# A change to a kernel

A Trainium2 kernel in raw Bass. Each change is traced through the code before it is run; then its result is given, and at the end why.

## The inputs

From the reference program:

~~~python
kernel_name = 'mk_seq_preln_d2_jaxref_r8_4b84d8'
~~~

The reference program's inputs, by name, type and shape:

~~~text
L0_attn_in_features: float32 [16, 256, 128]
L0_attn_Wq: float32 [128, 128]
L0_attn_Wk: float32 [128, 128]
L0_attn_Wv: float32 [128, 128]
L0_attn_Wo: float32 [128, 128]
L0_ffn_router_w: float32 [128, 8]
L0_ffn_router_b: float32 [8]
L0_ffn_w1: float32 [8, 128, 512]
L0_ffn_b1: float32 [8, 512]
L0_ffn_w2: float32 [8, 512, 128]
L0_ffn_b2: float32 [8, 128]
L1_attn_wq: float32 [64, 128]
L1_attn_wk: float32 [64, 128]
L1_attn_wv: float32 [64, 128]
L1_attn_wo: float32 [128, 64]
L1_ffn_w_gate: float32 [128, 8]
L1_ffn_b_gate: float32 [8]
L1_ffn_W1: float32 [8, 128, 512]
L1_ffn_b1: float32 [8, 512]
L1_ffn_W2: float32 [8, 512, 128]
L1_ffn_b2: float32 [8, 128]
~~~

## The kernel

This version passes the check below. Parts that the changes do not touch are left out, as marked.

~~~python
import concourse.bass as bass
from concourse import mybir
from concourse.alu_op_type import AluOpType as ALU
from contextlib import ExitStack
F32 = mybir.dt.float32
BF16 = mybir.dt.bfloat16
I32 = mybir.dt.int32
ACT = mybir.ActivationFunctionType
AX = mybir.AxisListType
P = 128
NSEQ, S, D = 16, 256, 128
TPS = S // P
NT = NSEQ * TPS
# ... lines 14 to 24 left out
def load_inputs(nc, t, dram):
    with ExitStack() as ctx:
# ... lines 27 to 32 left out
        def _(sp):
# ... lines 34 to 43 left out
            for name in ("b2r0", "b2r1"):
                sp.dma_start(t[name][:].rearrange("p e d -> p (e d)"), dram[name].to_broadcast([P, E * D])).then_inc(loaded, 16)
# ... lines 46 to 49 left out
        def _(pool):
            nc.gpsimd.memset(t["ident"][:], 0.0).then_inc(iota_base, 1)
# ... lines 52 to 55 left out
            for name in ("ident", "identb"):
# ... lines 57 to 78 left out
            nc.vector.tensor_copy(t["before"][:], t["tri"][:, 0:P])
            nc.vector.tensor_copy(t["onesb"][:], t["tri"][:, P:2 * P])
def norm_scales(nc, t):
    with ExitStack() as ctx:
        step = ctx.enter_context(nc.semaphore("norm_step"))
# ... lines 84 to 89 left out
        def _(dve):
# ... lines 91 to 98 left out
            nc.vector.scalar_tensor_tensor(out=tmp[:, 3, :], in0=tmp[:, 1, :], scalar=1.0 / D, in1=tmp[:, 2, :],
# ... lines 100 to 106 left out
def causal_attention(nc, t, scratch):
# ... lines 108 to 111 left out
    with ExitStack() as ctx:
        def sb(name, shape, dt):
            return ctx.enter_context(nc.sbuf_tensor(name, shape, dt))
        def sem(name):
            return ctx.enter_context(nc.semaphore(name))
        xn = sb("xn", [P, TPS, D], F32)
        xnT = [sb(f"xnT{i}", [D, S], F32) for i in range(2)]
        parts = sb("parts", [P, 2, NPART, S], BF16)
        resid = sb("resid", [P, 2, S], F32)
        mx = sb("mx", [P, TPS, H], F32)
        mres = sb("mres", [P, TPS, H], F32)
        mpad = sb("mpad", [P, TPS, P], BF16)
        mparts = mpad[:, :, 0:NPART * H].rearrange("p s (a h) -> p s a h", h=H)
        mT = sb("mT", [NPART * H, S], BF16)
        pT = [sb(f"pT{u}", [P, 3 * 512], F32) for u in range(NQ)]
        oT = [sb(f"oT{i}", [P, NQ, S], F32) for i in range(2)]
        rcp = sb("rcp", [P, TPS, H], F32)
        on = sb("on", [P, TPS, D], F32)
        onT = sb("onT", [D, S], F32)
        qst, kst, vaug = t["qst"], t["kst"], t["vaug"]
        ident, identb = t["ident"], t["identb"]
# ... lines 133 to 136 left out
        xn_ready, xnT_done, xnT_ready = sem("xn_ready"), sem("xnT_done"), sem("xnT_ready")
        qk_done, part1_ready, resid_ready = sem("qk_done"), sem("part1_ready"), sem("resid_ready")
        part2_ready, parts_ready = sem("part2_ready"), sem("parts_ready")
        parts_stored = [sem(f"parts_stored{i}") for i in range(2)]
        stack_loaded = [sem(f"stack_loaded{i}") for i in range(NB)]
        def transfers(c, r, n, k):
            return (c + (n - r)) * (k * 16 // n)
        unit_done, unit_reduced = sem("unit_done"), sem("unit_reduced")
        msplit, mparts_ready = sem("msplit"), sem("mparts_ready")
        mT_done, mT_ready, mrows_loaded = sem("mT_done"), sem("mT_ready"), sem("mrows_loaded")
        v_done, v_ready = sem("v_done"), sem("v_ready")
        scores_done, probs_ready, av_done, oT_ready = sem("scores_done"), sem("probs_ready"), sem("av_done"), sem("oT_ready")
        o_done, rcp_ready, on_ready = sem("o_done"), sem("rcp_ready"), sem("on_ready")
        onT_done, onT_ready, out_done, x_added = sem("onT_done"), sem("onT_ready"), sem("out_done"), sem("x_added")
        stats_done = sem("stats_done")
# ... lines 152 to 154 left out
        def run(eng, body, prologue, tail):
# ... lines 156 to 158 left out
            with eng.Fori(0, (NSEQ - 4) // NB) as i:
                for k in range(2, 2 + NB):
                    body(i * NB + k, k % NB)
            body(NSEQ - 2, (NSEQ - 2) % NB, s1=False)
            body(NSEQ - 1, (NSEQ - 1) % NB, s1=False, s2=False)
            tail(NSEQ - 1, (NSEQ - 1) % NB)
        @block.tensor
        def _(pe):
            def transpose_x(c, r, reduced):
# ... lines 168 to 172 left out
                for s in range(TPS):
                    last = nc.tensor.transpose(max_ps[:, 0, s * P:(s + 1) * P], xn[:, s, :], ident[:])
# ... lines 175 to 260 left out
            def transpose_o(c, r):
# ... lines 262 to 266 left out
                for s in range(TPS):
                    for u in range(NQ):
                        last = nc.tensor.transpose(mix_ps[:, s, u * P:(u + 1) * P], oT[r % 2][:, u, s * P:(s + 1) * P], ident[:])
                last.then_inc(o_done, 1)
            def t_v(c):
                return c + 2 if not isinstance(c, int) else min(c + 2, NSEQ)
            def transpose_on(c):
                pe.wait_ge(on_ready, c + 1)
                for s in range(TPS):
                    last = nc.tensor.transpose(mix_ps[:, 0, s * P:(s + 1) * P], on[:, s, :], ident[:])
# ... lines 277 to 291 left out
            def body(b, r, s1=True, s2=True, s4=True):
                before, after, later = (r - 1) % NB, (r + 1) % NB, (r + 2) % NB
                seen = b + 3 if s1 else NSEQ
# ... lines 295 to 343 left out
        def _(act):
            def copy_xT(c, r):
# ... lines 346 to 350 left out
                nc.scalar.copy(xnT[r % 2][:], max_ps[:, 0, 0:S]).then_inc(xnT_ready, 1)
            def first_part(c, r):
# ... lines 353 to 355 left out
                nc.scalar.copy(parts[:, :, 0, :], max_ps[:, 1, :].rearrange("p (w s) -> p w s", w=2)).then_inc(part1_ready, 1)
            def copy_mT(c, r):
# ... lines 358 to 360 left out
                nc.scalar.copy(mT[:], max_ps[:, 0, :].bitcast(BF16)[0:NPART * H, 0:S]).then_inc(mT_ready, 1)
# ... lines 362 to 371 left out
            def copy_onT(c):
# ... lines 373 to 375 left out
                nc.scalar.copy(onT[:], mix_ps[:, 0, 0:S]).then_inc(onT_ready, 1)
# ... lines 377 to 496 left out
                    take_v(b + 1, (r + 1) % NB)
                if s4:
                    add_x(b - 1)
            def tail(b, r):
                take_oT(b, r, 1)
                normalise_o(b)
                add_x(b)
            run(dve, body, prologue, tail)
        @block.gpsimd
        def _(pool):
            def other_parts(c):
                pool.wait_ge(part2_ready, c + 1)
                nc.gpsimd.tensor_tensor(parts[:, :, 2, :], resid[:], parts[:, :, 1, :],
                                        ALU.subtract).then_inc(parts_ready, 1)
            def prologue():
                other_parts(0)
                other_parts(1)
            def body(b, r, s1=True, s2=True, s4=True):
                if s1:
                    other_parts(b + 2)
            run(pool, body, prologue, lambda b, r: None)
        @block.sync
        def _(sp):
            def store_parts(c, r):
                p = r % 2
                ready, readers = value(sp, c + 1), value(sp, transfers(c - 2, (r - 2) % NB, NB, LD))
                sp.wait_ge(parts_ready, ready)
                if counts(readers):
                    sp.wait_ge(stack_loaded[(r - 2) % NB], readers)
                sp.dma_start(scratch[p].rearrange("w a d h s -> (d h) (w a) s"), parts[:].rearrange("p w a s -> p (w a) s")
                             ).then_inc(parts_stored[p], 16)
            def load_stack(c, r):
                p = r % 2
                stored, read = value(sp, transfers(c, p, 2, WR)), value(sp, NQ * (c - 3))
                sp.wait_ge(parts_stored[p], stored)
                if counts(read):
                    sp.wait_ge(scores_done, read)
                for i in range(NPART):
                    rows = slice(NPART * i * DH, NPART * (i + 1) * DH)
                    sp.dma_start(kst[r][rows, :, :], scratch[p][1].rearrange("a d h s -> (a d) (h s)")).then_inc(stack_loaded[r], 16)
                for i in range(NPART):
                    for a in range(NPART):
                        rows = slice((NPART * i + a) * DH, (NPART * i + a + 1) * DH)
                        sp.dma_start(qst[r][rows, :, :], scratch[p][0, i].rearrange("d h s -> d (h s)")).then_inc(stack_loaded[r], 16)
            cleared = t["queue"].rearrange("(c p r) d -> c p (r d)", c=NSEQ, p=P)
            def clear_queue(c):
                sp.dma_start(cleared[bass.ds(c, 1), :, :].rearrange("a p f -> p (a f)"), t["nothing"][:]).then_inc(t["queue_cleared"], 16)
            def prologue():
                for c in range(2):
                    store_parts(c, c)
                    load_stack(c, c)
            def body(b, r, s1=True, s2=True, s4=True):
                if s1:
                    store_parts(b + 2, (r + 2) % NB)
                    load_stack(b + 2, (r + 2) % NB)
                clear_queue(b)
            run(sp, body, prologue, lambda b, r: None)
E, FF = 8, 512
FC = FF // P
RT = 2 * P
PK = 2 * FF + FC
NOWHERE = 1 << 20
GT = 8
CAP = NT * P
def n_tiles(slots):
    return (slots * NT * P - E) // RT + E
NCST = E + 16 + n_tiles(2) + E + E + 2
def route(nc, t, slots, w):
    NTL, J, NG = n_tiles(slots), slots * GT, NT // GT
    GH = GT // 2
    x, mean, rstd, cst, queue = t["x"], t["mean"], t["rstd"], t["cst"], t["queue"]
    o = E + 16 + n_tiles(2)
    rev, thr, tix = cst[:, 0:E], cst[:, E:E + 16], cst[:, E + 16:E + 16 + NTL]
    region, enum, seat_no = cst[:, o:o + E], cst[:, o + E:o + 2 * E], cst[:, o + 2 * E:o + 2 * E + 2]
    ones = t["tri"][:, P:2 * P]
    gates, pads, tidx = t["gates"], t["pads"], t["tidx"]
    with ExitStack() as ctx:
        def sb(name, shape, dt):
            return ctx.enter_context(nc.sbuf_tensor(f"{name}_{w}", shape, dt))
        def ps(name, shape):
# ... lines 577 to 583 stand in the diff
        cand, l2 = sb("cand", [P, GT, E], F32), sb("l2", [P, GT, E], F32)
        top, cmax = sb("top", [P, 2, NT], F32), sb("cmax", [P, GT], F32)
        gtmp, gexp = sb("gtmp", [P, 3, NT], F32), sb("gexp", [P, NT, E], F32)
        pick = sb("pick", [P, J + 1, E], BF16)
        place, posf = sb("place", [P, J, E], F32), sb("posf", [P, J], F32)
        filled = sb("filled", [P, E], F32)
        tcmp, tl, ends = sb("tcmp", [P, E, 16], F32), sb("tl", [P, E], F32), sb("ends", [P, E], F32)
        past, here = sb("past", [P, NTL, E], F32), sb("here", [P, NTL, E], F32)
        ef, first, row, left = sb("ef", [P, NTL], F32), sb("first", [P, NTL], F32), sb("row", [P, NTL], F32), sb("left", [P, NTL], F32)
        padf = sb("padf", [P, NTL, 2], F32)
# ... lines 594 to 600 stand in the diff
        block = ctx.enter_context(nc.Block())
        def over_e(a):
            return a.unsqueeze(2).to_broadcast([P, a.shape[1], E])
        @block.vector
        def _(dve):
            done = [0]
            def link(ins):
                done[0] += 1
# ... lines 609 to 617 stand in the diff
                    i = g * GT + k
                    nc.vector.tensor_scalar(xr[par][:, k, 0, 0:D], x[:, i, :], mean[:, i:i + 1], rstd[:, i:i + 1],
                                            ALU.subtract, ALU.mult).then_inc(xr_ready, 1)
            def pick_first(src, topk, k):
                link(nc.vector.reduce_max(topk, src, axis=AX.X))
                link(nc.vector.tensor_tensor(cand[:], src, over_e(topk), ALU.is_equal))
                link(nc.vector.tensor_tensor(cand[:], cand[:], rev.unsqueeze(1).to_broadcast([P, GT, E]), ALU.mult))
                link(nc.vector.reduce_max(cmax[:], cand[:], axis=AX.X))
                return nc.vector.tensor_tensor(pick[:, k * GT:(k + 1) * GT, :], cand[:], over_e(cmax[:]), ALU.is_equal)
            def choose(g):
                ts = slice(g * GT, (g + 1) * GT)
                dve.wait_ge(lg_done, g + 1)
                ins = nc.vector.tensor_tensor(lg[:, ts, :], lg_ps[g % 2][:], t[f"br{w}"][:].unsqueeze(1).to_broadcast([P, GT, E]), ALU.add)
                ins.then_inc(lg_read, 1)
                dve.wait_ge(lg_read, g + 1)
                if g >= 1:
                    dve.wait_ge(ranked, g)
                last = pick_first(lg[:, ts, :], top[:, 0, ts], 0)
                if slots == 2:
                    link(last)
                    link(nc.vector.scalar_tensor_tensor(out=l2[:], in0=pick[:, 0:GT, :], scalar=MASKED, in1=lg[:, ts, :],
                                                        op0=ALU.mult, op1=ALU.add))
                    last = pick_first(l2[:], top[:, 1, ts], 1)
                last.then_inc(picked, 1)
            def seat(g):
                ts = slice(g * GT, (g + 1) * GT)
                dve.wait_ge(ranked, g + 1)
                link(nc.vector.tensor_tensor(place[:], rank_ps[:, 0:J, :], filled[:].unsqueeze(1).to_broadcast([P, J, E]), ALU.add))
                link(nc.vector.tensor_tensor(place[:], place[:], pick[:, 0:J, :], ALU.mult))
                nc.vector.tensor_tensor(filled[:], rank_ps[:, J, :], filled[:], ALU.add).then_inc(rank_read, 1)
                link(nc.vector.reduce_sum(posf[:], place[:], axis=AX.X))
# ... lines 649 to 654 stand in the diff
            dve.wait_ge(step, done[0])
            normalise(0)
            normalise(1)
            for g in range(NG):
                choose(g)
                seat(g)
                if g + 2 < NG:
                    normalise(g + 2)
            if slots == 2:
                nc.vector.tensor_tensor(gtmp[:, 0, :], top[:, 1, :], top[:, 0, :], ALU.subtract).then_inc(gate_in, 1)
            else:
                nc.vector.tensor_tensor(gexp[:], lg[:], over_e(top[:, 0, :]), ALU.subtract).then_inc(gate_in, 1)
            link(nc.vector.tensor_tensor(ends[:], filled[:], region, ALU.subtract))
            link(nc.vector.tensor_tensor(tcmp[:], ends[:].unsqueeze(2).to_broadcast([P, E, 16]),
                                         thr.unsqueeze(1).to_broadcast([P, E, 16]), ALU.is_gt))
            link(nc.vector.reduce_sum(tl[:], tcmp[:], axis=AX.X))
            link(nc.vector.tensor_tensor_scan(ends[:], ones[:, 0:E], tl[:], 0.0, ALU.mult, ALU.add))
            link(nc.vector.tensor_tensor(past[:], ends[:].unsqueeze(1).to_broadcast([P, NTL, E]), over_e(tix), ALU.is_le))
            link(nc.vector.reduce_sum(ef[:], past[:], axis=AX.X))
            link(nc.vector.tensor_scalar(ef[:], ef[:], float(E - 1), None, ALU.min))
            nc.vector.tensor_copy(tidx[:, 0, 0:NTL], ef[:])
            link(nc.vector.tensor_tensor(past[:, :, 0:E - 1], past[:, :, 0:E - 1], tl[:, 0:E - 1].unsqueeze(1).to_broadcast([P, NTL, E - 1]), ALU.mult))
            link(nc.vector.tensor_tensor(here[:], over_e(ef[:]), enum.unsqueeze(1).to_broadcast([P, NTL, E]), ALU.is_equal))
            link(nc.vector.reduce_sum(first[:], past[:, :, 0:E - 1], axis=AX.X))
            link(nc.vector.tensor_tensor(here[:], here[:], filled[:].unsqueeze(1).to_broadcast([P, NTL, E]), ALU.mult))
            link(nc.vector.reduce_sum(left[:], here[:], axis=AX.X))
            link(nc.vector.tensor_tensor(row[:], tix, first[:], ALU.subtract))
            link(nc.vector.tensor_scalar(row[:], row[:], float(RT), None, ALU.mult))
            link(nc.vector.scalar_tensor_tensor(out=row[:], in0=ef[:], scalar=float(CAP), in1=row[:], op0=ALU.mult, op1=ALU.add))
            link(nc.vector.tensor_tensor(left[:], left[:], row[:], ALU.subtract))
            nc.vector.tensor_scalar(tidx[:, 1, 0:NTL], row[:], float(E * CAP - RT), None, ALU.min)
            link(nc.vector.tensor_tensor(padf[:], seat_no.unsqueeze(1).to_broadcast([P, NTL, 2]),
                                         left[:].unsqueeze(2).to_broadcast([P, NTL, 2]), ALU.is_ge))
            nc.vector.tensor_scalar(pads[:, 0:2 * NTL], padf[:].rearrange("p n s -> p (n s)"), float(NOWHERE), None, ALU.mult)
            dve.wait_ge(gate_exp, 1)
            if slots == 2:
                link(nc.vector.tensor_scalar(gtmp[:, 2, :], gtmp[:, 1, :], 1.0, None, ALU.add))
                link(nc.vector.reciprocal(gates[:, 0, :], gtmp[:, 2, :]))
                nc.vector.tensor_tensor(gates[:, 1, :], gtmp[:, 1, :], gates[:, 0, :], ALU.mult)
            else:
                link(nc.vector.reduce_sum(gtmp[:, 2, :], gexp[:], axis=AX.X))
                nc.vector.reciprocal(gates[:, 0, :], gtmp[:, 2, :])
        @block.scalar
        def _(act):
            for g in range(NG):
                for h in range(2):
                    n = 2 * g + h
                    act.wait_ge(xT_done, n + 1)
                    if n >= 2:
                        act.wait_ge(lg_done, g)
# ... lines 705 to 711 stand in the diff
            else:
                nc.scalar.activation(gexp[:], gexp[:], ACT.Exp).then_inc(gate_exp, 1)
        @block.tensor
        def _(pe):
            def logits(g):
                for h in range(2):
                    n = 2 * g + h
                    pe.wait_ge(xr_ready, GT * g + GH * (h + 1))
# ... lines 720 to 726 stand in the diff
                for h in range(2):
                    pe.wait_ge(xT_ready, 2 * g + h + 1)
                    for k in range(GH):
                        last = nc.tensor.matmul(lg_ps[g % 2][:, h * GH + k, :], xrT[h][:, k * P:(k + 1) * P], t[f"wr{w}"][:],
                                                start=True, stop=True)
                last.then_inc(lg_done, 1)
            def rank(g):
                pe.wait_ge(picked, g + 1)
                if g >= 1:
                    pe.wait_ge(rank_read, g)
                    pe.wait_ge(seated, g)
                nc.tensor.matmul(rank_ps[:].rearrange("p j e -> p (j e)"), t["before"][:], pick[:].rearrange("p j e -> p (j e)"),
                                 start=True, stop=False, skip_group_check=True)
                for j in range(J):
                    last = nc.tensor.matmul(rank_ps[:, j + 1:J + 1, :], t["onesb"][:],
                                            pick[:, j:j + 1, :].to_broadcast([P, J - j, E]), start=False, stop=(j == J - 1),
                                            skip_group_check=True)
                last.then_inc(ranked, 1)
            logits(0)
            for g in range(NG):
                if g + 1 < NG:
                    logits(g + 1)
                rank(g)
        @block.gpsimd
        def _(pool):
            pool.wait_ge(t["queue_cleared"], 16 * NSEQ)
            for g in range(NG):
                pool.wait_ge(xr_ready, GT * (g + 1))
                pool.wait_ge(seated, g + 1)
                for k in range(slots):
                    if k == 1:
                        pool.wait_ge(both_ready, g + 1)
# ... lines 759 to 767 stand in the diff
    with ExitStack() as ctx:
        def sb(name, shape, n=2, dt=F32):
            return [ctx.enter_context(nc.sbuf_tensor(f"{name}{i}_{w}", shape, dt)) for i in range(n)]
        def ps(name, shape):
            return ctx.enter_context(nc.psum_tensor(f"{name}_{w}", shape, F32))
        def sem(name):
            return ctx.enter_context(nc.semaphore(name))
        xt, xT, hT, yt = sb("xt", [P, 2, D + 1], 4), sb("xT", [P, RT]), sb("hT", [P, FC, RT]), sb("yt", [P, 2, D])
        b2r = t[f"b2r{w}"]
        w1, w2 = sb("w1b", [P, FF + FC]), sb("w2b", [P, FF])
        go = sb("go", [P, 2], 4, I32)
        h_ps = [ps(f"h_ps{i}", [P, 2, 512]) for i in range(2)]
        xT_ps = ps("xT_ps", [P, 512])
        y_ps = [ps(f"y_ps{i}", [P, 512]) for i in range(2)]
        xt_loaded = [sem(f"xt_loaded{i}") for i in range(4)]
        y_stored = [sem(f"y_stored{i}") for i in range(2)]
        xT_done, xT_ready, w1_ready, w2_ready = sem("xT_done"), sem("xT_ready"), sem("w1_ready"), sem("w2_ready")
        go_ready = sem("go_ready")
        h_done, hT_ready, y_done, y_ready = sem("h_done"), sem("hT_ready"), sem("y_done"), sem("y_ready")
        block = ctx.enter_context(nc.Block())
        def run(eng, body):
            for i in range(4):
                body(i, i)
            with eng.Fori(1, (NTL - 3) // 4) as i:
                for r in range(4):
                    body(i * 4 + r, r)
            for i in range(NTL - 3, NTL + 2):
                body(i, i % 4)
        def has(i):
            return not isinstance(i, int) or 0 <= i < NTL
        def gathered(i, r):
            return (i + (4 - r)) * 4
        @block.gpsimd
        def _(pool):
            last_place = pool.to_reg(slots * NT * P - 1)
            def scatter(i, par, r):
                ready = value(pool, i + 1)
                pool.wait_ge(t["packs_loaded"], 16)
                pool.wait_ge(go_ready, ready)
                pool.wait_ge(y_ready, ready)
                for s in range(2):
                    nc.gpsimd.indirect_dma_start(out=ys, out_offset=bass.IndirectOffsetOnAxis(ap=go[r][:, s:s + 1].bitcast(mybir.dt.uint32), axis=0),
                                                 in_=yt[par][:, s, :], in_offset=None, bounds_check=last_place,
                                                 oob_is_err=False).then_inc(y_stored[par], 16)
            def body(i, r):
                if has(i - 2):
                    scatter(i - 2, r % 2, (r + 2) % 4)
            run(pool, body)
            for par in range(2):
                pool.wait_ge(y_stored[par], 32 * ((NTL + 1 - par) // 2))
        @block.sync
        def _(sp):
            def load(i, r):
                row = sp.value_load(tidx[0:1, 1, bass.ds(i, 1)], min_val=0, max_val=E * CAP - RT)
                free = value(sp, i - 3)
                if counts(free):
                    sp.wait_ge(xT_done, free)
                    sp.wait_ge(go_ready, free)
                sp.dma_start(xt[r][:].rearrange("p s d -> p (s d)"),
                             queue[bass.ds(row, RT), :].rearrange("(p s) d -> p (s d)", s=2)).then_inc(xt_loaded[r], 16)
            for i in range(3):
                load(i, i)
            def body(i, r):
                if has(i + 3):
                    load(i + 3, (r + 3) % 4)
            run(sp, body)
        @block.vector
        def _(dve):
            def expert(i):
                return nc.vector.value_load(tidx[0:1, 0, bass.ds(i, 1)], min_val=0, max_val=E - 1)
            def take_go(i, r):
                dve.wait_ge(xt_loaded[r], gathered(i, r))
                if not isinstance(i, int) or i >= 4:
                    dve.wait_ge(y_stored[r % 2], (i - 2 - r % 2) * 16)
                nc.vector.tensor_tensor(go[r][:].unsqueeze(2), xt[r][:, :, D:D + 1].bitcast(I32), pads[:, bass.ds(i * 2, 2)].unsqueeze(2),
                                        ALU.bitwise_or).then_inc(go_ready, 1)
            def copy_w1(i, par):
                e = expert(i)
                if counts(i - 1):
                    dve.wait_ge(h_done, i - 1)
                if counts(i - 1):
                    dve.wait_ge(hT_ready, i - 1)
                nc.vector.tensor_copy(w1[par][:], wpack[:, bass.ds(e, 1), 0:FF + FC].rearrange("p a f -> p (a f)")).then_inc(w1_ready, 1)
            def copy_w2(i, par):
                e = expert(i)
                if counts(i - 1):
                    dve.wait_ge(y_done, i - 1)
                nc.vector.tensor_copy(w2[par][:], wpack[:, bass.ds(e, 1), FF + FC:PK].rearrange("p a f -> p (a f)")).then_inc(w2_ready, 1)
            def take_xT(i, par):
                dve.wait_ge(xT_done, i + 1)
                if counts(i - 1):
                    dve.wait_ge(h_done, i - 1)
                nc.vector.tensor_copy(xT[par][:], xT_ps[:, 0:RT]).then_inc(xT_ready, 1)
            def take_y(i, par):
                e = expert(i)
                dve.wait_ge(y_done, i + 1)
                if not isinstance(i, int) or i >= 2:
                    dve.wait_ge(y_stored[par], (i - par) * 16)
                bias = b2r[:, bass.ds(e, 1), :].to_broadcast([P, 2, D])
                nc.vector.tensor_tensor(yt[par][:], y_ps[par][:, 0:RT].rearrange("p (s d) -> p s d", d=D), bias,
                                        ALU.add).then_inc(y_ready, 1)
# ... lines 869 to 881 stand in the diff
                    copy_w2(i, par)
            run(dve, body)
        @block.scalar
        def _(act):
            def relu(i, par):
                act.wait_ge(h_done, i + 1)
                if counts(i - 1):
                    act.wait_ge(y_done, i - 1)
                for c in range(FC):
                    last = nc.scalar.activation(hT[par][:, c, :], h_ps[par][:, c // 2, (c % 2) * RT:(c % 2 + 1) * RT],
                                                ACT.Relu, bias=w1[par][:, FF + c:FF + c + 1])
                last.then_inc(hT_ready, 1)
            def body(i, r):
                par = r % 2
                if has(i):
                    relu(i, par)
            run(act, body)
        @block.tensor
        def _(pe):
            def transpose_in(i, r):
                pe.wait_ge(xt_loaded[r], gathered(i, r))
                if counts(i):
                    pe.wait_ge(xT_ready, i)
                for s in range(2):
                    last = nc.tensor.transpose(xT_ps[:, s * P:(s + 1) * P], xt[r][:, s, 0:D], ident[:])
                last.then_inc(xT_done, 1)
            def hidden(i, par):
                pe.wait_ge(xT_ready, i + 1)
                pe.wait_ge(w1_ready, i + 1)
                if counts(i - 1):
                    pe.wait_ge(hT_ready, i - 1)
                for c in range(FC):
                    last = nc.tensor.matmul(h_ps[par][:, c // 2, (c % 2) * RT:(c % 2 + 1) * RT], w1[par][:, c * P:(c + 1) * P],
                                            xT[par][:], start=True, stop=True)
                last.then_inc(h_done, 1)
            def second(i, par):
                pe.wait_ge(hT_ready, i + 1)
                pe.wait_ge(w2_ready, i + 1)
                if counts(i - 1):
                    pe.wait_ge(y_ready, i - 1)
                for s in range(2):
                    for c in range(FC):
                        last = nc.tensor.matmul(y_ps[par][:, s * D:(s + 1) * D], hT[par][:, c, s * P:(s + 1) * P],
                                                w2[par][:, c * D:(c + 1) * D], start=(c == 0), stop=(c == FC - 1))
                last.then_inc(y_done, 1)
            transpose_in(0, 0)
            def body(i, r):
                par = r % 2
                first = isinstance(i, int) and i == 0
                if first:
                    hidden(i, par)
                if has(i + 1):
                    transpose_in(i + 1, (r + 1) % 4)
                if has(i) and not first:
                    hidden(i, par)
                if has(i - 1):
                    second(i - 1, 1 - par)
            run(pe, body)
def combine(nc, t, slots, w, ys, out=None):
    x, gates = t["x"], t["gates"]
    NCH = 8
    CT = NT // NCH
    ys_v = ys.rearrange("(k c t p) d -> k c p t d", k=2, c=NCH, p=P)
    if out is not None:
        out_v = out.rearrange("(c t p) d -> c p t d", c=NCH, p=P)
    with ExitStack() as ctx:
        back = ctx.enter_context(nc.sbuf_tensor(f"back_{w}", [P, slots, NT, D], F32))
        loaded = [ctx.enter_context(nc.semaphore(f"loaded{i}")) for i in range(NCH)]
        added = [ctx.enter_context(nc.semaphore(f"added{k}")) for k in range(slots)]
        weighed, stored = ctx.enter_context(nc.semaphore("weighed")), ctx.enter_context(nc.semaphore("stored"))
        block = ctx.enter_context(nc.Block())
        @block.sync
        def _(sp):
            for c in range(NCH):
                for k in range(slots):
                    sp.dma_start(back[:, k, c * CT:(c + 1) * CT, :], ys_v[k, c]).then_inc(loaded[c], 16)
            if out is not None:
                for c in range(NCH):
                    sp.wait_ge(added[slots - 1], (c + 1) * CT)
                    sp.dma_start(out_v[c], x[:, c * CT:(c + 1) * CT, :]).then_inc(stored, 16)
                sp.wait_ge(stored, 16 * NCH)
        if slots == 2:
            @block.scalar
            def _(act):
                for j in range(NT):
                    if j % CT == 0:
                        act.wait_ge(loaded[j // CT], 16 * slots)
# ... lines 969 to 975 left out
        def _(dve):
            for i in range(NT + 1):
                if i < NT:
                    if slots == 2:
                        dve.wait_ge(added[0], i + 1)
                    elif i % CT == 0:
                        dve.wait_ge(loaded[i // CT], 16 * slots)
                    nc.vector.scalar_tensor_tensor(out=x[:, i, :], in0=back[:, slots - 1, i, :], scalar=gates[:, slots - 1, i:i + 1],
                                                   in1=x[:, i, :], op0=ALU.mult, op1=ALU.add).then_inc(added[slots - 1], 1)
                if out is None and i > 0:
                    dve.wait_ge(added[slots - 1], i)
                    nc.vector.bn_stats(t["stats"][:, i - 1, :], x[:, i - 1, :])
DL = 64
def linear_attention(nc, t, dram):
    x, mean, rstd, ident = t["x"], t["mean"], t["rstd"], t["ident"]
    LAST = 4
    with ExitStack() as ctx:
        def sb(name, shape):
            return [ctx.enter_context(nc.sbuf_tensor(f"{name}{i}", shape, F32)) for i in range(2)]
        def ps(name, shape):
            return ctx.enter_context(nc.psum_tensor(name, shape, F32))
        def sem(name):
            return ctx.enter_context(nc.semaphore(name))
        xn, xnT, kv = sb("lxn", [P, TPS, D]), sb("lxnT", [D, S]), sb("lkv", [P, TPS, 2 * DL])
        qT = [ctx.enter_context(nc.sbuf_tensor(f"lqT{i}", [DL, S], F32)) for i in range(4)]
        eT, f = sb("leT", [DL, P]), sb("lf", [DL, D])
# ... lines 1002 to 1004 left out
        zeroed, xn_ready, x_done, xnT_ready = sem("zeroed"), sem("xn_ready"), sem("x_done"), sem("xnT_ready")
        qkv_done, qkv_ready, e_done, e_ready = sem("qkv_done"), sem("qkv_ready"), sem("e_done"), sem("e_ready")
        f_done, f_ready, o_done, x_added, stats_done = sem("f_done"), sem("f_ready"), sem("o_done"), sem("x_added"), sem("stats_done")
        block = ctx.enter_context(nc.Block())
        def has(i):
            return not isinstance(i, int) or 0 <= i < NSEQ
        def run(eng, body):
            for i in range(6):
                body(i, i % 4)
            with eng.Fori(1, NSEQ // 4 - 1) as i:
                for r in range(4):
                    body(i * 4 + (2 + r), (2 + r) % 4)
            for i in range(NSEQ - 2, NSEQ + LAST):
# ... lines 1018 to 1022 left out
        def _(dve):
# ... lines 1024 to 1042 left out
            def body(i, r):
                if has(i + 1) and not (isinstance(i, int) and i + 1 >= NSEQ):
                    normalise_next(i, r)
                if has(i - 4):
# ... lines 1047 to 1051 left out
        def _(act):
            act.wait_ge(zeroed, 2)
            def body(i, r):
                if has(i - 3):
# ... lines 1056 to 1059 left out
                    nc.scalar.mul(f[(r + 1) % 2][:], f_ps[0:DL, 0:D], (3.0 / DL) ** 0.5).then_inc(f_ready, 1)
                if has(i - 2):
# ... lines 1062 to 1065 left out
                    nc.scalar.copy(eT[r % 2][:, 0:DL], e_ps[0:DL, 0:DL]).then_inc(e_ready, 1)
                if has(i - 1):
# ... lines 1068 to 1074 left out
                    nc.scalar.copy(qT[(r + 3) % 4][:], qkv_ps[p][0:DL, 0:S])
                    nc.scalar.copy(kv[p][:].rearrange("p s d -> p (s d)"), qkv_ps[p][:, S:2 * S]).then_inc(qkv_ready, 1)
                if has(i):
# ... lines 1078 to 1080 left out
                    nc.scalar.copy(xnT[r % 2][:], x_ps[:, 0:S]).then_inc(xnT_ready, 1)
            run(act, body)
        @block.tensor
        def _(pe):
            def body(i, r):
                p, q = r % 2, (r + 1) % 2
                if has(i - 4):
# ... lines 1088 to 1095 left out
                if has(i - 3):
# ... lines 1097 to 1100 left out
                    nc.tensor.matmul(f_ps[:, 0:D], eT[q][:], t["wo1"][:], start=True, stop=True).then_inc(f_done, 1)
                if has(i - 2):
# ... lines 1103 to 1110 left out
                if has(i - 1):
# ... lines 1112 to 1120 left out
                if has(i):
# ... lines 1122 to 1124 left out
                    for s in range(TPS):
                        last = nc.tensor.transpose(x_ps[:, s * P:(s + 1) * P], xn[p][:, s, :], ident[:])
                    last.then_inc(x_done, 1)
            run(pe, body)
def program(nc, dram):
    ys = nc.dram_tensor("expert_rows", (2 * NT * P, D), F32).ap()
    scratch = [nc.dram_tensor(f"parts_scratch{i}", (2, NPART, DH, H, S), BF16).ap() for i in range(2)]
    with ExitStack() as ctx:
        t = {"queue": nc.dram_tensor("expert_queues", (E * CAP, D + 1), F32).ap(), "packs_loaded": ctx.enter_context(nc.semaphore("packs_loaded")),
             "queue_cleared": ctx.enter_context(nc.semaphore("queue_cleared"))}
# ... lines 1135 to 1137 left out
        alloc(ctx, ("x", [P, NT, D], F32), ("stats", [P, NT, 6], F32), ("mean", [P, NT], F32), ("rstd", [P, NT], F32),
              ("ntmp", [P, 5, NT], F32), ("eps", [P, 1], F32), ("ident", [P, P], F32), ("identb", [P, P], BF16),
              ("wr0", [D, E], F32), ("br0", [P, E], F32), ("wr1", [D, E], F32), ("br1", [P, E], F32), ("b2r0", [P, E, D], F32), ("b2r1", [P, E, D], F32),
              ("cst", [P, NCST], F32), ("ids", [P, NT, 2], I32), ("tri", [P, 2 * P], F32), ("before", [P, P], BF16), ("onesb", [P, P], BF16),
              ("wq1", [D, DL], F32), ("wkv1", [D, 2 * DL], F32), ("wo1", [DL, D], F32),
              ("gates", [P, 2, NT], F32), ("pads", [P, 2 * n_tiles(2)], I32), ("tidx", [P, 2, n_tiles(2)], I32),
              ("wpack0", [P, E, PK], F32))
        with ExitStack() as c1:
            alloc(c1, ("wq0", [D, D], F32), ("wk0", [D, D], F32), ("wv0", [D, D], F32), ("wo0", [D, D], F32),
# ... lines 1147 to 1149 left out
            alloc(c1, ("nothing", [P, E * CAP // NSEQ // P * (D + 1)], F32))
# ... lines 1151 to 1165 left out
def kernel(**inputs):
# ... lines 1167 to 1171 left out
    def by_feature(w):
        return lay(w.reshape(H, DH, D).transpose(2, 1, 0).reshape(D, D))
    def pack(w1, b1, w2):
        w1, b1, w2 = (_np.asarray(a) for a in (w1, b1, w2))
        parts = [w1, b1.reshape(E, FC, P).transpose(0, 2, 1), w2.reshape(E, FC, P, D).transpose(0, 2, 1, 3).reshape(E, P, FF)]
# ... lines 1177 to 1184 left out
    arrays = {
        "x": lay(x.reshape(NT * P, D)),
# ... lines 1187 to 1192 left out
        "b2r0": lay(i["L0_ffn_b2"].reshape(1, E * D)), "b2r1": lay(i["L1_ffn_b2"].reshape(1, E * D)),
# ... lines 1194 to 1200 left out
    dram["out"] = nc.dram_tensor("out_x", (NT * P, D), F32, kind="ExternalOutput").ap()
# ... lines 1202 to 1204 left out
~~~

## The check

Each version is built for the chip and then run in the instruction-level simulator with its race detector on. The run must end, and the outputs must be finite and agree with the reference within bounds. A version can fail by a data race, a semaphore race, a deadlock, NaN or inf, wrong values, a read of memory that it has not written, or a refusal by the build. The simulator fills memory that was never written with NaN and refuses most reads of bytes that still belong to an earlier tile. The race detector takes semaphore waits and drains, with what follows from them, as order. Queue order serves between TensorE's matmuls and transposes, except in the row-tile case below; on another engine it does not order a compute instruction's write after an earlier compute instruction's read, whatever the distance. It also counts as data races, when nothing orders them, two engines on one PSUM bank and 32-partition quadrant, reads included; two matmuls from different row tiles of one tiling mode into one bank and quadrant; and two Pool instructions in which different Q7 cores both read or both write the same 16 partitions, the cores being counted from each operand's start partition. A wait on an engine's compute instruction covers its earlier compute instructions. Most reads of SBUF or PSUM bytes last written under another tensor's name are refused, padding included.

## Change 1, to the kernel above

~~~diff
--- before.py
+++ after.py
@@ -577,7 +577,7 @@
             return ctx.enter_context(nc.psum_tensor(f"{name}_{w}", shape, F32))
         def sem(name):
             return ctx.enter_context(nc.semaphore(name))
-        xr = [sb(f"xr{i}", [P, GT, slots, D + 1], F32) for i in range(2)]
+        xr = [sb(f"xr{i}", [P, GT, slots, D + 1], F32) for i in range(NG)]
         xrT = [sb(f"xrT{i}", [P, GH * P], F32) for i in range(2)]
         seats = sb("seats", [P, slots, NT], mybir.dt.uint32)
         lg = sb("lg", [P, NT, E], F32)
@@ -594,7 +594,7 @@
         xT_ps = [ps(f"xT_ps{i}", [P, 512]) for i in range(2)]
         lg_ps = [ps(f"lg_ps{i}", [P, GT, E]) for i in range(2)]
         rank_ps = ps("rank_ps", [P, J + 1, E])
-        scattered = [sem(f"scattered{i}") for i in range(2)]
+        scattered = sem("scattered")
         xr_ready, both_ready, xT_done, xT_ready = sem("xr_ready"), sem("both_ready"), sem("xT_done"), sem("xT_ready")
         lg_done, lg_read, picked, ranked, rank_read = sem("lg_done"), sem("lg_read"), sem("picked"), sem("ranked"), sem("rank_read")
         seated, gate_in, gate_exp, step = sem("seated"), sem("gate_in"), sem("gate_exp"), sem("step")
@@ -609,9 +609,7 @@
                 ins.then_inc(step, 1)
                 dve.wait_ge(step, done[0])
             def normalise(g):
-                par = g % 2
-                if g >= 2:
-                    dve.wait_ge(scattered[par], 16 * J * (g // 2))
+                par = g
                 nc.vector.tensor_copy(xr[par][:, :, :, D:D + 1].bitcast(I32).rearrange("p t k a -> p t (k a)"),
                                       t["ids"][:, g * GT:(g + 1) * GT, 0:slots])
                 for k in range(GT):
@@ -649,6 +647,7 @@
                 nc.vector.tensor_copy(seats[:, :, ts], posf[:].rearrange("p (k t) -> p k t", k=slots)).then_inc(seated, 1)
                 dve.wait_ge(seated, g + 1)
                 dve.wait_ge(rank_read, g + 1)
+            dve.wait_ge(t["queue_cleared"], 16 * NSEQ)
             nc.vector.memset(pick[:], 0.0).then_inc(step, 1)
             link(nc.vector.tensor_copy(filled[:], region))
             done[0] += 1
@@ -705,7 +704,7 @@
                     nc.scalar.copy(xrT[h][:], xT_ps[h][:]).then_inc(xT_ready, 1)
                 if slots == 2:
                     act.wait_ge(xr_ready, GT * (g + 1))
-                    nc.scalar.copy(xr[g % 2][:, :, 1, 0:D], xr[g % 2][:, :, 0, 0:D]).then_inc(both_ready, 1)
+                    nc.scalar.copy(xr[g][:, :, 1, 0:D], xr[g][:, :, 0, 0:D]).then_inc(both_ready, 1)
             act.wait_ge(gate_in, 1)
             if slots == 2:
                 nc.scalar.activation(gtmp[:, 1, :], gtmp[:, 0, :], ACT.Exp).then_inc(gate_exp, 1)
@@ -720,7 +719,7 @@
                     if n >= 2:
                         pe.wait_ge(xT_ready, n - 1)
                     for k in range(GH):
-                        last = nc.tensor.transpose(xT_ps[h][:, k * P:(k + 1) * P], xr[g % 2][:, h * GH + k, 0, 0:D], t["ident"][:])
+                        last = nc.tensor.transpose(xT_ps[h][:, k * P:(k + 1) * P], xr[g][:, h * GH + k, 0, 0:D], t["ident"][:])
                     last.then_inc(xT_done, 1)
                 if g >= 2:
                     pe.wait_ge(lg_read, g - 1)
@@ -759,9 +758,8 @@
                     for i in range(GT):
                         n = g * GT + i
                         nc.gpsimd.indirect_dma_start(out=queue, out_offset=bass.IndirectOffsetOnAxis(ap=seats[:, k, n:n + 1], axis=0),
-                                                     in_=xr[g % 2][:, i, k, :], in_offset=None).then_inc(scattered[g % 2], 16)
-            for par in range(2):
-                pool.wait_ge(scattered[par], 16 * J * (NG // 2))
+                                                     in_=xr[g][:, i, k, :], in_offset=None).then_inc(scattered, 16)
+            pool.wait_ge(scattered, 16 * J * NG)
 def experts(nc, t, slots, w, ys):
     NTL, pads, tidx, queue = n_tiles(slots), t["pads"], t["tidx"], t["queue"]
     ident, wpack = t["ident"], t[f"wpack{w}"]
@@ -869,13 +867,13 @@
             dve.wait_ge(t["packs_loaded"], 16 * (w + 1))
             copy_w1(0, 0)
             take_xT(0, 0)
-            take_go(0, 0)
             def body(i, r):
                 par = r % 2
                 if has(i + 1):
                     copy_w1(i + 1, 1 - par)
                     take_xT(i + 1, 1 - par)
-                    take_go(i + 1, (r + 1) % 4)
+                if has(i - 1):
+                    take_go(i - 1, (r - 1) % 4)
                 if has(i - 2):
                     take_y(i - 2, par)
                 if has(i):
~~~

### Trace

1. Hunks in order. (a) `xr` grows from 2 buffers to `NG` = 32/8 = 4. (b) `scattered` becomes one semaphore. (c) `normalise` takes `par = g` and drops its wait on `scattered[par]`. (d) DVE gains `dve.wait_ge(t["queue_cleared"], 16 * NSEQ)` before the `pick` memset. (e) The ACT copy indexes `xr[g]`. (f) So does the PE transpose. (g) The Pool scatter reads `xr[g]`, and one final wait on 16·J·NG replaces two. (h) In `experts`, the prologue `take_go(0, 0)` goes, and `take_go(i + 1, ...)` becomes `take_go(i - 1, (r - 1) % 4)`, still before `take_y`.

2. Space and names. `NG` is bound at the top of `route`, before `xr`. One buffer at slots=2 is 8·2·129·4 = 8256 bytes, so growth is 16512. The printed persistent tensors come to about 64 KB, of which `wpack0` is 8·1028·4 = 32896 and `x` 16384. A `wpack1` of the same size gives about 97 KB. The printed `route` tensors with four `xr` are near 45 KB, so the sum is near 142 KB, or about 150 KB even if `nothing` (16·129·4 = 8256) is still live. The Trainium skill's SBUF page gives about 208 KiB usable. Names are `xr0_w` to `xr3_w`, and none repeats.

3. Does any `xr` buffer now get written twice? `normalise(0)` and `normalise(1)` run first, then `normalise(g + 2)` for g=0,1 gives 2 and 3. Each index is used once per `route`, so the dropped wait guarded a reuse that no longer exists. `experts` may take over the bytes, but Pool ends with a wait for all scatters inside the block.

4. Did the dropped wait also order something else on DVE? `pick` is rewritten in `choose(g)` only after `ranked >= g`. `lg_ps` is read after `lg_done`. `seats[:, :, ts]` is a fresh slice per group. `place`, `cand` and `cmax` are rewritten after `link` waits or after `ranked >= g+1`, which follows `picked`. `filled` and `posf` are covered by `rank_read` and `seated`, waited for at the end of `seat`. Nothing leaned on `scattered`.

5. Are all bytes of a scattered row written? Column D of both slots comes from the `ids` copy, and slot 0 from the eight `tensor_scalar`s. Slot 1 columns 0:D come from ACT after `xr_ready >= GT*(g+1)`. Pool waits `xr_ready >= 8(g+1)`, and the wait on the last increment covers the earlier unsignalled `ids` copy. For k=1 it waits `both_ready >= g+1`. PE waits `8g + 4(h+1)`: for g=3, h=1 that is 32, exactly the total of 4·8 increments.

6. The single semaphore. With slots=2, J=16 and scatters number 2·8·4 = 64, giving 1024 = 16·16·4. With slots=1, 32 scatters give 512 = 16·8·4. The DMA page warns that DMAs in flight sharing a semaphore make intermediate counts meaningless. The only wait left is for the full total, which needs every increment.

7. The larger `xr` may lie over freed first-phase bytes such as `nothing`, still read by `clear_queue` DMAs. Who writes there first? `normalise(0)` on DVE comes after the new wait for 16·16 = 256, the full count of sixteen clears. ACT writes `xrT` only after `xT_done`, which needs `xr_ready`, hence after that wait. The clears are issued on SP, whose body waits for nothing in `route`, so this cannot deadlock. In a second `route` the count is already 256. The placement of the allocations in `program` is left out; the printed wait is ahead of every DVE write in the block.

8. `take_go` coverage. For slots=2, `NTL` = 8184//256 + 8 = 39. Bodies are 0..3, then Fori 4..35, then 36..40. `has(-1)` is false at body 0, body 1 does tile 0, body 4 does tile 3, and body 39 does tile 38. Body 40 asks for tile 39 and skips. For slots=1, `NTL` = 23 and bodies are 0..3, 4..19, 20..24, so tile 22 is done in body 23. Each tile gets exactly one increment of `go_ready`.

9. Slot arithmetic. Body 4 has r=0, so tile 3 uses slot (−1)%4 = 3, with `gathered` = (3+1)·4 = 16, its first load. Tile 7 waits 32. Tile 38 has slot 2, (38+2)·4 = 160 = ten loads. Could a later load into that slot already be raising `xt_loaded[r]`? Load j waits `go_ready >= j-3`, which is `take_go(j-4)` itself, so no.

10. Does the later `take_go` close a cycle? Load(j) now needs DVE body j−3. That body first does `take_xT(j-2)`, needing load(j−2) only. `load(4)` waits `go_ready >= 1` from body 1, whose `take_xT(2)` needs the prologue load 2. A middle trip, load(20), waits for 17 from body 17, whose `take_xT(18)` needs load 18. PE needs tile j only in its body j−1. Pool's scatter of tile t needs `go` from DVE body t+1 and `y` from body t+2, so `y` stays the later one. `take_y(t)` waits for scatter t−2, whose `go` came in body t−1. No edge runs forward.

11. Is `go[r]` free when overwritten, and is its wait unambiguous? Tile 4, in body 5, waits `y_stored[0] >= 32`, meaning scatters of tile 0 are complete. Now `take_y(2)` in body 4 has already run, so scatter(2) may be in flight on the same semaphore. Could its partial increments stand in for scatter(0)'s? `take_y(2)` itself waited `(2-0)*16` = 32 before raising `y_ready`, and scatter(2) needs `y_ready >= 3`. So scatter(0)'s 32 precede every increment of scatter(2). In general `take_y(j-2)` waits `(j-2-par)*16`, the same number `take_go(j)` uses, one body earlier. This closes both the overwrite and the shared-count suspicion.

12. The first runtime value changes: tile 3 inside Fori waits `(3-2-1)*16` = 0, where formerly the first was tile 5 with 32. Zero is met at once and not negative, and `go[3]` has no earlier user. Parity is that of the tile, since `(r - 1) % 4` is passed.

13. Column D of `xt[r]` is now read later. Load(i+3), which overwrites tile i−1, waits `go_ready >= i`, so the read is complete. `take_go`'s operands are unchanged. `take_y` follows it and writes `yt`, which is disjoint.

14. Weighing. No overwrite, count or cycle fault was found. The riskiest access is `go[r]` rewritten while a same-parity scatter is in flight, closed by the equal wait in `take_y`, `dve.wait_ge(y_stored[par], (i - par) * 16)`. Next is a possible overlap with the old `nothing`, closed by the added `queue_cleared` wait. The remaining doubt is the unseen allocation order and how the race detector treats step 11's already met wait. The forecast is a pass.

Verdict before the run: it passes the check (chance of passing: 88 in 100).

### Result

The version passed the check. It also gave the right result on a Trainium2 chip.

## Why change 1 passed

A near version failed with a data race:

~~~text
RaceCondition: Single-core race (core 0)
WRITE(pick_0) without proper synchronization with prior op READ(nothing) that updates queue_cleared to 256, but this WRITE only waited on queue_cleared >= 208. The prior op is SDMA packets on HWDGE queue of SP (qSPDynamicHW) engines 0,1,2,3,4,5,6,7,8,9,10,11,12,13,14,15 (#241 on engine 0).
Prior Instruction I-3268 :  SP DMACopy out=[dt.float32@expert_queues_set+3962880:[[2064, 128], [1, 2064]]] in=[dt.float32@nothing_set:[[2064, 128], [1, 2064]]] queue=qSPDynamicHW mode=Copy oob_is_err=True cce_op=AluOpType.bypass single_packet=False ant_dge_precooked=True  update:S[queue_cleared]+=16
[cut]
~~~

From that version to this one:

~~~diff
--- before.py
+++ after.py
@@ -648,4 +648,5 @@
                 dve.wait_ge(seated, g + 1)
                 dve.wait_ge(rank_read, g + 1)
+            dve.wait_ge(t["queue_cleared"], 16 * NSEQ)
             nc.vector.memset(pick[:], 0.0).then_inc(step, 1)
             link(nc.vector.tensor_copy(filled[:], region))
~~~

The easiest break was `pick` laid over `nothing`. `clear_queue(c)` reads `nothing` by DMA sixteen times on SP, and nothing printed on DVE waited for the last of them. Growing `xr` by two buffers, of 8256 bytes each at slots=2, moves the later tensors 16512 bytes up (half of that at slots=1; which one `pick_0` belongs to is not printed). In the near version the memset of `pick` then wrote bytes whose last reads DVE had not waited for. Its message names WRITE(pick_0) against READ(nothing) "that updates queue_cleared to 256", with only 208 = 13·16 waited for; how 208 was inherited is not printed. The one differing line, `dve.wait_ge(t["queue_cleared"], 16 * NSEQ)`, asks for 256, all sixteen clears, ahead of every DVE write in `route`.

The rule comes from the message, and the Trainium skill's DMA page agrees: a DMA is finished only at its full semaphore increment.

The kernel before the change also had that memset ahead of any DVE wait on `scattered`, so `pick` was likely kept safe there by its address. From `normalise(2)` on, the removed wait also passed Pool's `queue_cleared` wait to DVE.

The other changes hold: each `xr[g]` is written once per `route`, `scattered` is read only at its full total, and `take_y(j-2)` has waited for `take_go(j)`'s count one body earlier.

The trace in hindsight. The forecast was right. Step 7 decided it: overlap with `nothing`, closed by the added wait. It has one false answer: "Who writes there first? `normalise(0)`". The first DVE write is `nc.vector.memset(pick[:], 0.0)`, and the message names `pick_0`; the wait precedes both. Step 4's "Nothing leaned on `scattered`" is too wide: from `normalise(2)` that wait also carried Pool's `queue_cleared` order; whether tensors written later overlap `nothing` is not printed. Recounts agree: 1024 and 512 for `scattered`, 39 and 23 tiles, 160 for tile 38, 0 for tile 3. Step 7 rested on the left-out allocation order; step 2 guessed `wpack1`. The pass settles both doubts left in step 14 for the checker.

To carry over. When a kernel enlarges a buffer or drops a wait, check whether tensors shifted in SBUF now cover the source of DMAs still in flight, and whether their first writer waits for the full DMA count.
